# A change to a kernel

A Trainium2 kernel in raw Bass. Each change is traced through the code before it is run; then its result is given, and at the end why.

## The inputs

The reference program's inputs, by name, type and shape:

~~~text
L0_attn_x: float32 [4, 1024, 256]
L0_attn_qkv_w: float32 [256, 768]
L0_attn_qkv_b: float32 [768]
L0_attn_rq_w: float32 [256, 64]
L0_attn_rq_b: float32 [64]
L0_attn_rkv_w: float32 [256, 128]
L0_attn_rkv_b: float32 [128]
L0_attn_rout_w: float32 [64, 256]
L0_attn_rout_b: float32 [256]
L0_attn_out_w: float32 [256, 256]
L0_attn_out_b: float32 [256]
L0_attn_gl_w: float32 [16, 1]
L0_attn_gr_w: float32 [16, 1]
L0_ffn_attn_mask: bool [1024, 1024]
L0_ffn_Wg: float32 [256, 16]
L0_ffn_Wq: float32 [16, 256, 64]
L0_ffn_bq: float32 [16, 64]
L0_ffn_Wkv: float32 [16, 256, 128]
L0_ffn_bkv: float32 [16, 128]
L0_ffn_Wo: float32 [16, 64, 256]
L0_ffn_bo: float32 [256]
L0_ffn_ln_g: float32 [256]
L0_ffn_ln_b: float32 [256]
L0_c: float32 [4, 256]
L0_wmod: float32 [256, 1536]
~~~

## The kernel

This version passes the check below. Parts that the changes do not touch are left out, as marked.

~~~python
from contextlib import ExitStack
import concourse.bass as bass
from concourse import mybir
F32 = mybir.dt.float32
BF16 = mybir.dt.bfloat16
ALU = mybir.AluOpType
ACT = mybir.ActivationFunctionType
AX_X = mybir.AxisListType.X
B, S, D = 4, 1024, 256
P = 128
KC = D // P
H, HD = 16, 16
NB = S // P
NT = B * NB
LH, LT, LD = 4, 64, 64
CH = S // LT
CPB = P // CH
VC = HD + 2
NTERM = 6
KS = NTERM * HD
NP = H // 2
NG = H // 4
RING = 4
QG = P // 4
WIN = P + QG
S_HEADS = ((0, 3), (3, 6), (6, 9), (9, 12), (12, 14), (14, 16))
NS = len(S_HEADS)
LAST_ST, LAST_PV, LAST_MAX = 6, 0, 4
EPS = 1e-5
BIG = -1.0e9
Q_TERMS = (0, 0, 0, 1, 1, 2)
K_TERMS = (0, 1, 2, 0, 1, 0)
LEAD = 4
BASE = 6
Y_BASE = 3
SU_SILU, SU_MODT, SU_ROWS = 3, 9, 22
SU_PRE = SU_ROWS + 13
SU_ALL = SU_PRE + B // 2
SP_LOADED, SP_ZERO, SP_SCALED = 4, 10, 14
SP_ALL = SP_SCALED + B // 2
SA_EXP, SA_QK = 1, 3
C_ID, C_SM, C_SM0, C_RV = 0, P, P + 2 * QG, P + 2 * QG + P
C_RV1 = C_RV + 2 * LD
C_IND = C_RV1 + LD
C_VAL = C_IND + P
C_BRK = C_VAL + 1
C_BD = C_BRK + 1
LTX = LT + S // CH - CPB
C_END = C_BD + LH * LTX
R_V, R_RV = 0, D
R_G, R_B, R_O = R_RV + LD, R_RV + LD + D, R_RV + LD + 2 * D
R_GL, R_GR = R_O + D, R_O + D + HD
R_END = R_GR + HD
def build(nc, x, qk_b, sel, qkv_w, rq_w, rq_b, rkv_w, rk_b, rout_w, rout_b, out_w, c_t, wmod, rows, consts, out):
    ctx = ExitStack()
    with ctx:
        def sb(name, shape, dt=F32):
            return ctx.enter_context(nc.sbuf_tensor(name, shape, dt))
        def bank(name):
            return ctx.enter_context(nc.psum_tensor(name, [P, 512], F32))
        started = {"PE": [], "DVE": [], "ACT": [], "POOL": []}
        def sem(name):
            return ctx.enter_context(nc.semaphore(name))
        def counted(name, engine):
            s = sem(name)
            started[engine].append((s, BASE))
            return s
        x_all = sb("x_all", [P, NT * D])
        cst = sb("cst", [P, C_END])
        row = sb("row", [P, R_END])
        ident = cst[:, C_ID:C_ID + P]
# ... lines 72 to 76 left out
        bv = sb("bv", [P, H, HD + 1])
# ... lines 78 to 96 left out
        half = sb("half", [P, 1])
# ... lines 98 to 100 left out
        bqk = sb("bqk", [P, 2, KC])
        qkf = sb("qkf", [P, 2, KC, 2 * P])
        terms = sb("terms", [P, 2, 3, KC, 2 * P], BF16)
        qst = sb("qst", [P, 2, H, 2 * P], BF16)
        kst = sb("kst", [P, H, NB, P], BF16)
        vp = sb("vp", [P, RING, H, VC])
        rqT = sb("rqT", [P, 2, P])
        bd = sb("bd", [P, 2, LH * LT])
        rvb = sb("rvb", [P, LD])
        bvd = sb("bvd", [P, 2, 2, P])
        mtok = sb("mtok", [P, P], BF16)
        pr = sb("pr", [P, H, 2, P])
        oT = sb("oT", [P, 4 * P])
        lneg = sb("lneg", [P, LH])
        le = sb("le", [P, LH * LT])
# ... lines 116 to 139 left out
        h3 = h2a
        ux = sb("ux", [P, D])
        y = sb("y", [P, 2, D])
        wm = pr[:, 0:12, :, :].rearrange("p h a n -> p (h a n)").rearrange("p (k n) -> p k n", k=KC)
        gt = pr[:, 12:16, :, :].rearrange("p h a n -> p (h a n)")
        wv_in = y[:, :, :].rearrange("p a d -> p (a d)")
        wo_in = rem[:, 0:2, :, :].rearrange("p r h k -> p (r h k)")[:, 0:KC * D]
        p_a, p_qkv, p_misc = bank("p_a"), bank("p_qkv"), bank("p_misc")
        p_x = [bank("p_x0"), bank("p_x1")]
        p_y = [bank("p_y0"), bank("p_y1")]
        p_pv = bank("p_pv")
        mrow6 = x_all[0:B, 2 * NB * D:3 * NB * D].rearrange("p (j d) -> p j d", d=D)
        ga = x_all[:, 3 * NB * D:(3 * NB + B) * D]
        mod_rows = nc.dram_tensor("mod_rows", (6, B, D), F32, kind="Internal").ap()
        scr = [nc.dram_tensor(f"scr_{c}", (3 * KC, P, 2 * P), BF16, kind="Internal").ap() for c in "qk"]
        loaded_c, loaded_m, loaded_m2 = sem("loaded_c"), sem("loaded_m"), sem("loaded_m2")
        loaded_k, loaded_bd, loaded_w = sem("loaded_k"), sem("loaded_bd"), sem("loaded_w")
        rows_stored, loaded_g, loaded_t = sem("rows_stored"), sem("loaded_g"), sem("loaded_t")
        loaded_q, loaded_x0, loaded_x = sem("loaded_q"), sem("loaded_x0"), sem("loaded_x")
# ... lines 159 to 163 left out
        su_dve, su_act, su_pe, su_pool = sem("setup_dve"), sem("setup_act"), sem("setup_pe"), sem("setup_pool")
# ... lines 165 to 178 left out
        mT_psum, shift_ready = counted("mT_psum", "PE"), counted("shift_ready", "ACT")
        st_psum = [counted(f"st_psum{i}", "PE") for i in range(NP)]
        exp_done = [counted(f"exp_done{i}", "ACT") for i in range(NP)]
        masked = [counted(f"masked{g}", "POOL") for g in range(NG)]
        pv_psum = [counted(f"pv_psum{g}", "PE") for g in range(NG)]
# ... lines 184 to 187 left out
        loT_psum, loT_ready = counted("loT_psum", "PE"), counted("loT_ready", "ACT")
# ... lines 189 to 196 left out
        xb_ready = counted("xb_ready", "POOL")
        out_psum, x1_ready = counted("out_psum", "PE"), counted("x1_ready", "DVE")
# ... lines 199 to 204 left out
        def done(t):
            return min(t, NT - 1) + 1 + BASE
        def x_of(t):
            return x_all[:, t * D:(t + 1) * D]
        def per_batch(tile, t, width=D):
            return tile[:, (t // NB) * width:(t // NB + 1) * width]
        def heads(ap, k=HD):
            return ap.rearrange("p (h k) -> p h k", k=k)
        def bc(ap, n):
            return ap.unsqueeze(2).to_broadcast([ap.shape[0], ap.shape[1], n])
        def seen(t):
            return LT // 2 if t % NB < NB // 2 else LT
        def by_head(ap, t):
            return ap[:, 0:LH * seen(t)].rearrange("p (h l) -> p h l", h=LH)
        def pair_of(t):
            return t - t % 2
        def halves(t, per):
            return per * (t // 2 + 1 + Y_BASE)
        def q_of(t):
            return qst[:, t // 2 % 2, :, :].rearrange("p h (r n) -> p h r n", n=P)[:, :, t % 2, :]
        def scale_wo(eng, b, setup_sem):
            return eng.tensor_tensor(wo[:, b * KC * D:(b + 1) * KC * D].rearrange("p (k n) -> p k n", k=KC),
                                     wo_in.rearrange("p (k n) -> p k n", k=KC),
                                     ga[:, b * D:(b + 1) * D].unsqueeze(1).to_broadcast([P, KC, D]), ALU.mult)\
                      .then_inc(setup_sem, 1)
        block = ctx.enter_context(nc.Block())
        def stages_of(n):
            return "".join(c for c, t in zip("APQKSTCD", (n + LEAD, n + 3, n + 2, n + 1, n, n - 1, n - 2, n - 3)) if 0 <= t < NT)
        def run(slot):
            for n in range(NT + 3):
                slot(n, stages_of(n))
        def stored(t):
            return 16 * (t // 2 + 1 + Y_BASE)
        @block.sync
        def _(sp):
# ... lines 240 to 258 left out
            def store_rows():
                sp.wait_ge(su_dve, SU_ROWS)
                sp.dma_start(mod_rows.rearrange("j b d -> b j d"), mrow6[:, 0:6, :]).then_inc(rows_stored, 16)
                sp.wait_ge(rows_stored, 16)
                sp.dma_start(ga, mod_rows[0].rearrange("b d -> (b d)").partition_broadcast(P)).then_inc(loaded_g, 16)
                for j, tile in enumerate((obg, s1, c1, g3, b3)):
                    sp.dma_start(tile[:, :], mod_rows[1 + j].rearrange("b d -> (b d)").partition_broadcast(P))\
                      .then_inc(loaded_t, 16)
            def load_batch(b):
                if b > 1:
                    sp.wait_ge(su_dve, SU_ALL)
                    sp.wait_ge(su_pool, SP_ALL)
                sp.dma_start(x_all[:, b * NB * D:(b + 1) * NB * D].rearrange("p (t d) -> p t d", d=D),
                             x[b * NB:(b + 1) * NB].rearrange("t p d -> p t d")).then_inc(loaded_x, 16)
            def store_terms(r):
                half = r % 2
                sp.wait_ge(part3_ready, done(r))
                sp.wait_ge(stack_loaded[half], halves(r - 2, 16 * NTERM))
                sp.dma_start(scr[half].rearrange("t p n -> p t n"), terms[:, half, :, :, :].rearrange("p s b n -> p (s b) n"))\
                  .then_inc(terms_stored[half], 16)
            def load_stack(r):
                half = r % 2
                pair = pair_of(r)
                sp.wait_ge(terms_stored[half], halves(r, 16))
                sp.wait_ge(st_psum[LAST_ST], done(r - (7 if half else 3)))
                n = pair % NB
                for i in range(NTERM):
                    if half:
                        dst = kst[i * HD:(i + 1) * HD, :, n:n + 2, :].rearrange("d h r n -> d h (r n)")
                    else:
                        dst = qst[i * HD:(i + 1) * HD, n // 2 % 2, :, :]
                    s0 = (K_TERMS if half else Q_TERMS)[i] * KC
                    sp.dma_start(dst, scr[half][s0:s0 + KC].rearrange("b (h d) n -> d (b h) n", d=HD))\
                      .then_inc(stack_loaded[half], 16)
            def store(t):
                sp.wait_ge(y_ready, done(t))
                sp.dma_start(out[t],
                             y[:, t % 2, :]).then_inc(y_stored[t % 2], 16)
            def slot(t, stages):
                r, d = t + 2, t - 3
                Q, D_ = ("Q" in stages, "D" in stages)
                if Q:
                    store_terms(r)
                if Q and t % 2:
                    load_stack(r)
                if D_:
                    store(d)
                if Q and t % 2 == 0:
                    load_stack(r)
            for r in (0, 1):
                store_terms(r)
                load_stack(r)
            store_rows()
            for n in range(NT + 3):
                slot(n, stages_of(n))
                if n in (0, 2, 4):
                    load_batch(n // 2 + 1)
            for p in range(2):
                sp.wait_ge(y_stored[p], stored(NT - 2 + p))
        @block.gpsimd
        def _(pool):
# ... lines 320 to 332 left out
            def res1(t):
                pool.wait_ge(part1_ready, done(t))
                half = t % 2
                pool.tensor_tensor(qkf[:, half, :, :], qkf[:, half, :, :], terms[:, half, 0, :, :], ALU.subtract)\
                    .then_inc(res_ready, 1)
# ... lines 338 to 342 left out
            def mask(t, g):
                pool.wait_ge(exp_done[2 * g], done(t))
                pool.wait_ge(exp_done[2 * g + 1], done(t))
                own = pr[:, 4 * g:4 * g + 4, 1, :]
                ins = pool.affine_select(out=own, in_=own, compare_op=ALU.is_ge, fill=0.0, base=-1,
                                         pattern=[[0, 4], [1, P]], channel_multiplier=-1)
                if t % NB:
                    prev = pr[:, 4 * g:4 * g + 4, 0, :]
                    ins = pool.affine_select(out=prev, in_=prev, compare_op=ALU.is_ge, fill=0.0, base=-1,
                                             pattern=[[0, 4], [-P, P]], channel_multiplier=P + 1)
                ins.then_inc(masked[g], 1)
# ... lines 354 to 359 left out
            def rstd2_of(t):
                power(ve2, rstd2, ve2_ready, rstd2_ready, t)
            def rstd3_of(t):
                power(ve3, rstd3, ve3_ready, rstd3_ready, t)
# ... lines 364 to 369 left out
            def add_bias(t):
                pool.wait_ge(x1_ready, done(t - 1))
                if t == 0:
                    pool.wait_ge(loaded_t, 16 * 5)
                elif t % NB == 0:
                    pool.wait_ge(loaded_x, 16 * (t // NB))
                pool.tensor_tensor(xb[:, :], x_of(t), per_batch(obg, t), ALU.add).then_inc(xb_ready, 1)
            def add_u(t):
                pool.wait_ge(x1_ready, done(t))
                pool.wait_ge(y_ready, done(t - 1))
                pool.tensor_tensor(ux[:, :], x1[:, t % 2, :], per_batch(b3, t), ALU.add).then_inc(ux_ready, 1)
            def slot(t, stages):
                a, r, m, c, d = t + LEAD, t + 2, t - 1, t - 2, t - 3
                A, Q, T, C, D = ("A" in stages, "Q" in stages, "T" in stages, "C" in stages, "D" in stages)
                if Q:
                    res1(r)
                if A:
                    rstd1(a)
                if Q:
                    part3(r)
                if D:
                    add_u(d)
                if C:
                    add_bias(c)
                    difference(c)
                if D:
                    rstd2_of(d)
                if T:
                    mask(m, 0)
                    mask(m, 1)
                    mask(m, 2)
                if D:
                    rstd3_of(d)
                if T:
                    mask(m, 3)
# ... lines 405 to 421 left out
        def _(act):
# ... lines 423 to 443 left out
            def modulated(t):
                act.wait_ge(hT_psum, done(t))
                act.wait_ge(v_psum, done(t - 4))
                act.wait_ge(lat_psum, done(t - 4))
                act.wait_ge(qk_psum, done(t - 3))
                for k in range(KC):
                    ins = act.activation(hT[:, t % 4, k, :], p_a[:, k * P:(k + 1) * P], ACT.Identity,
                                         scale=mod_t[:, 8 * (t // NB) + k:8 * (t // NB) + k + 1],
                                         bias=mod_t[:, 8 * (t // NB) + KC + k:8 * (t // NB) + KC + k + 1])
                ins.then_inc(hT_ready, 1)
            def part1(t):
                half = t % 2
                act.wait_ge(qk_copied, done(t))
                act.wait_ge(terms_stored[half], halves(t - 2, 16))
                act.activation(terms[:, half, 0, :, :], qkf[:, half, :, :], ACT.Copy).then_inc(part1_ready, 1)
            def part2(t):
                half = t % 2
                act.wait_ge(res_ready, done(t))
                act.activation(terms[:, half, 1, :, :], qkf[:, half, :, :], ACT.Copy).then_inc(part2_ready, 1)
            def shift(t):
                act.wait_ge(mT_psum, done(t))
                act.wait_ge(st_psum[LAST_ST], done(t - 4))
                act.activation(q_of(t)[KS:KS + H, :, :], p_qkv[KS:KS + H, 0:P // 2].bitcast(BF16).unsqueeze(1).to_broadcast([H, H, P]),
                               ACT.Copy).then_inc(shift_ready, 1)
            def exps(t, i):
                act.wait_ge(st_psum[i], done(t))
                act.wait_ge(pv_psum[i // 2], done(t - 1))
                src = p_y[i % 2][:, :].rearrange("p (h a n) -> p h a n", h=2, a=2)
                if t % NB:
                    act.activation(pr[:, 2 * i:2 * i + 2, :, :], src, ACT.Exp).then_inc(exp_done[i], 1)
                else:
                    act.activation(pr[:, 2 * i:2 * i + 2, 1, :], src[:, :, 1, :], ACT.Exp).then_inc(exp_done[i], 1)
            def out_t(t):
                act.wait_ge(pv_psum[LAST_PV], done(t))
                act.wait_ge(o_psum, done(t - 1))
                act.activation(oT[:, :], p_pv[:, :], ACT.Copy).then_inc(oT_ready, 1)
            def lat_exp(t):
                act.wait_ge(lmx_ready, done(t))
                act.wait_ge(lp_ready, done(t - 1))
                for h in range(LH):
                    ins = act.activation(by_head(le, t)[:, h, :], by_head(p_a, t)[:, h, :], ACT.Exp, bias=lneg[:, h:h + 1],
                                         accum_out=lsum[:, h:h + 1])
                ins.then_inc(lexp_ready, 1)
# ... lines 487 to 491 left out
            def lat_oT(t):
                act.wait_ge(loT_psum, done(t))
                act.wait_ge(rem_psum, done(t - 1))
                act.activation(loT[0:LD, :], p_misc[0:LD, 0:P], ACT.Copy).then_inc(loT_ready, 1)
            def remote(t):
                act.wait_ge(rem_psum, done(t))
                act.wait_ge(mix_ready, done(t - RING))
                act.wait_ge(dif_ready, done(t - RING))
                act.activation(rem[:, t % RING, :, :].rearrange("p h k -> p (h k)"), p_qkv[:, 0:D + H], ACT.Copy)\
                   .then_inc(rem_ready, 1)
            def gate_tanh(t):
                act.wait_ge(dif_ready, done(t))
                act.wait_ge(tg_ready, done(t - 1))
                act.activation(th[:, :], dif[:, :, HD], ACT.Tanh, scale=0.5).then_inc(th_ready, 1)
            def mixed_t(t):
                act.wait_ge(mixT_psum, done(t))
                act.wait_ge(out_psum, done(t - 1))
                act.activation(mixT[:, :], p_misc[:, 0:D], ACT.Copy).then_inc(mixT_ready, 1)
            def slot(t, stages):
                a, r, m, c = t + LEAD, t + 2, t - 1, t - 2
                A, Q, S, T, C = ("A" in stages, "Q" in stages, "S" in stages, "T" in stages, "C" in stages)
                if Q:
                    part1(r)
                if C:
                    out_t(c)
                if Q:
                    part2(r)
                if T:
                    shift(m)
                    lat_oT(m)
                if S:
                    lat_exp(t)
                if T:
                    exps(m, 1)
                    exps(m, 0)
                if A:
                    modulated(a)
                if T:
                    exps(m, 2)
                    exps(m, 3)
                if C:
                    gate_tanh(c)
                if T:
                    remote(m)
                    exps(m, 5)
                    exps(m, 4)
                    exps(m, 7)
                    exps(m, 6)
                if C:
                    mixed_t(c)
                if S:
                    lat_pT(t)
# ... lines 544 to 556 left out
        def _(pe):
# ... lines 558 to 572 left out
            def ln_t(t):
                pe.wait_ge(xn_ready, done(t))
                pe.wait_ge(lexp_ready, done(t - LEAD))
                pe.wait_ge(hT_ready, done(t - 1))
                for k in range(KC):
                    ins = pe.transpose(p_a[:, k * P:(k + 1) * P], xn[:, t % 2, k * P:(k + 1) * P], ident)
                ins.then_inc(hT_psum, 1)
            def project_half(t):
                pair, half = pair_of(t), t % 2
                pe.wait_ge(hT_ready, done(pair + 1))
                pe.wait_ge(rem_ready, done(t - 4))
                pe.wait_ge(v_copied, done(t - 2))
                pe.wait_ge(qk_copied, done(t - 1))
                r = pair % 4
                for b in range(KC):
                    for k in range(KC):
                        ins = pe.matmul(p_qkv[:, 2 * b * P:2 * (b + 1) * P], wqk[:, k, half * D + b * P:half * D + (b + 1) * P],
                                        hT[:, r:r + 2, k, :], start=(k == 0), stop=(k == KC - 1))
                ins.then_inc(qk_psum, 1)
            def project_v(t):
                pe.wait_ge(hT_ready, done(t))
                pe.wait_ge(shift_ready, done(t - 2))
                pe.wait_ge(qk_copied, done(t + 1))
                for k in range(KC):
                    ins = pe.matmul(p_qkv[:, 0:H * (HD + 1)], hT[:, t % 4, k, :],
                                    wv[:, k, :, :].rearrange("p h k -> p (h k)"), start=(k == 0), stop=(k == KC - 1))
                ins.then_inc(v_psum, 1)
            def project_lat(t):
                pe.wait_ge(pooled_ready, done(t))
                pe.wait_ge(hT_ready, done(t + 3))
                w = seen(t)
                for k in range(KC):
                    pe.matmul(p_a[:, 0:P], wrq[:, k, :], hT[:, t % 4, k, :], start=(k == 0), stop=(k == KC - 1))
                for k in range(KC):
                    pe.matmul(p_a[:, 2 * P:2 * P + w], wrk[:, k, :], pooled[:, k, 0:w], start=(k == 0), stop=(k == KC - 1))
                for k in range(KC):
                    for j in range(0, P, w):
                        ins = pe.matmul(p_a[j:j + w, 3 * P:3 * P + LD], pooled[:, k, 0:w], wrv[:, k, :],
                                        start=(k == 0), stop=(k == KC - 1), tile_position=(0, j))
                ins.then_inc(lat_psum, 1)
            def scores(t, i):
                if i < 2 and t % 2 == 0:
                    for half in range(2):
                        pe.wait_ge(stack_loaded[half], halves(t + half, 16 * NTERM))
                pe.wait_ge(s_max[(i - 2) % NS], done(t if i >= 2 else t - 1))
                n = t % NB
                h0, h1 = S_HEADS[i]
                if n == 0:
                    own = p_x[i % 2][:, 0:(h1 - h0) * P].rearrange("p (h n) -> p h n", n=P)
                    pe.matmul(own, ident_bf[:, :], smask0[:, :].unsqueeze(1).to_broadcast([P, h1 - h0, P]), start=True, stop=True)
                    for h in range(h0, h1):
                        ins = pe.matmul(own[:, h - h0, :], q_of(t)[0:KS, h, :], kst[0:KS, h, n, :],
                                        start=False, stop=True, skip_group_check=True)
                else:
                    win = p_x[i % 2][:, 0:(h1 - h0) * WIN].rearrange("p (h n) -> p h n", n=WIN)
                    ends = win.rearrange("p h (e n) -> p h e n", n=QG)[:, :, 0:5:4, :]
                    for g in range(4):
                        pe.matmul(ends[g * QG:(g + 1) * QG], ident_bf[:, g * QG:(g + 1) * QG],
                                  edge[:, :].unsqueeze(1).to_broadcast([P, h1 - h0, 2 * QG]).rearrange("p h (e n) -> p h e n", n=QG),
                                  start=True, stop=True, tile_position=(0, g * QG))
                    for h in range(h0, h1):
                        keys = kst[0:KS, h, :, :].rearrange("p r n -> p (r n)")
                        for g in range(4):
                            at = n * P + g * QG - P
                            ins = pe.matmul(win[g * QG:(g + 1) * QG, h - h0, :], q_of(t)[0:KS, h, g * QG:(g + 1) * QG],
                                            keys[:, at:at + WIN], start=False, stop=True, skip_group_check=True,
                                            tile_position=(0, g * QG))
                ins.then_inc(s_psum[i], 1)
            def max_t(t):
                pe.wait_ge(s_max[LAST_MAX], done(t))
                pe.wait_ge(qk_copied, done(t + 3))
                pe.wait_ge(rem_ready, done(t - 1))
                pe.transpose(p_qkv[:, 0:P // 2].bitcast(BF16), mtok[:, :], ident_bf[:, :]).then_inc(mT_psum, 1)
            def scores_t(t, i):
                pe.wait_ge(shift_ready, done(t))
                pe.wait_ge(exp_done[(i - 2) % NP], done(t if i >= 2 else t - 1))
                n = t
                for h in (2 * i, 2 * i + 1):
                    at = (h % 2) * 2 * P
                    q = q_of(t)[0:KS + H, h, :]
                    if n % NB:
                        pe.matmul(p_y[i % 2][:, at:at + P], kst[0:KS + H, h, (n - 1) % NB, :], q, start=True, stop=True)
                    ins = pe.matmul(p_y[i % 2][:, at + P:at + 2 * P], kst[0:KS + H, h, n % NB, :], q,
                                    start=True, stop=True)
                ins.then_inc(st_psum[i], 1)
            def sum_v(t, g):
                pe.wait_ge(masked[g], done(t))
                pe.wait_ge(oT_ready, done(t - 1))
                n = t
                for a in range(0 if n % NB else 1, 2):
                    for j in range(4):
                        h = 4 * g + j
                        ins = pe.matmul(p_pv[32 * j:32 * j + VC, g * P:(g + 1) * P], vp[:, (n - 1 + a) % RING, h, :],
                                        pr[:, h, a, :], start=(a == 0 or n % NB == 0), stop=(a == 1),
                                        tile_position=(0, 32 * j))
                ins.then_inc(pv_psum[g], 1)
            def lat_scores(t):
                pe.wait_ge(rqT_ready, done(t))
                pe.wait_ge(lat_copied, done(t))
                pe.wait_ge(rvb_ready, done(t))
                pe.wait_ge(lpT_ready, done(t - 1))
                w = LH * seen(t)
                pe.matmul(p_a[:, 0:w], rqT[:, t % 2, :], bd[:, t % 2, 0:w],
                          start=True, stop=True).then_inc(ls_psum, 1)
            def lat_p_t(t):
                pe.wait_ge(lp_ready, done(t))
                pe.wait_ge(rqT_ready, done(t + 1))
                pe.wait_ge(lat_copied, done(t + 1))
                pe.wait_ge(rvb_ready, done(t + 1))
                for k in range(LH * seen(t) // P):
                    ins = pe.transpose(p_a[:, k * P:(k + 1) * P], lp[:, k * P:(k + 1) * P], ident)
                ins.then_inc(lpT_psum, 1)
            def lat_out_t(t):
                pe.wait_ge(lpT_ready, done(t))
                pe.wait_ge(bvd_ready, done(t))
                pe.wait_ge(x1_ready, done(t - 2))
                chunks = LH * seen(t) // P
                for k in range(chunks):
                    ins = pe.matmul(p_misc[:, 0:P], bvd[:, t % 2, k, :], lpT[:, k * P:(k + 1) * P],
                                    start=(k == 0), stop=(k == chunks - 1))
                ins.then_inc(loT_psum, 1)
            def lat_remote(t):
                pe.wait_ge(loT_ready, done(t))
                pe.wait_ge(v_copied, done(t + 2))
                pe.wait_ge(shift_ready, done(t))
                pe.matmul(p_qkv[:, 0:D + H], loT[:, :], wro[:, :, :].rearrange("p h k -> p (h k)"), start=True, stop=True).then_inc(rem_psum, 1)
            def out_tokens(t):
                pe.wait_ge(oT_ready, done(t))
                pe.wait_ge(loT_ready, done(t + 1))
                pe.wait_ge(x1_ready, done(t - 1))
                for g in range(4):
                    ins = pe.transpose(p_misc[:, g * P:(g + 1) * P], oT[:, g * P:(g + 1) * P], ident)
                ins.then_inc(o_psum, 1)
            def mixed_t(t):
                pe.wait_ge(mix_ready, done(t))
                pe.wait_ge(local_ready, done(t))
                for k in range(KC):
                    ins = pe.transpose(p_misc[:, k * P:(k + 1) * P], mix[:, k * P:(k + 1) * P], ident)
                ins.then_inc(mixT_psum, 1)
            def project_out(t):
                pe.wait_ge(mixT_ready, done(t))
                pe.wait_ge(su_dve, SU_ALL)
                pe.wait_ge(su_pool, SP_ALL)
                for k in range(KC):
                    ins = pe.matmul(p_misc[:, 0:D], mixT[:, k * P:(k + 1) * P],
                                    wo[:, (t // NB * KC + k) * D:(t // NB * KC + k + 1) * D],
                                    start=(k == 0), stop=(k == KC - 1))
                ins.then_inc(out_psum, 1)
            def slot(t, stages):
                a, h, k, m, c = t + LEAD, t + 3, t + 1, t - 1, t - 2
                A, PR, K, S, T, C = ("A" in stages, "P" in stages, "K" in stages, "S" in stages, "T" in stages, "C" in stages)
                if T:
                    max_t(m)
                if S:
                    scores(t, 1)
                    scores(t, 0)
                    lat_scores(t)
                if T:
                    lat_out_t(m)
                if S:
                    scores(t, 3)
                if K:
                    project_v(k)
                if T:
                    scores_t(m, 1)
                if C:
                    out_tokens(c)
                if T:
                    scores_t(m, 0)
                if S:
                    scores(t, 2)
                if A:
                    ln_t(a)
                if T:
                    lat_remote(m)
                if S:
                    scores(t, 5)
                if T:
                    scores_t(m, 3)
                    scores_t(m, 2)
                if K:
                    project_lat(k)
                if T:
                    scores_t(m, 5)
                    scores_t(m, 4)
                if PR:
                    project_half(h)
                if T:
                    scores_t(m, 7)
                    scores_t(m, 6)
                if S:
                    lat_p_t(t)
                    scores(t, 4)
                if C:
                    mixed_t(c)
                if T:
                    sum_v(m, 1)
                if C:
                    project_out(c)
                if T:
                    sum_v(m, 3)
                    sum_v(m, 2)
                    sum_v(m, 0)
            pe.wait_ge(su_dve, SU_MODT)
            b0, b1, b2, b3_ = 0, 1, 2, 3
            ln_t(b0)
# ... lines 779 to 795 left out
        def _(dve):
# ... lines 797 to 860 left out
                      dve.tensor_tensor(mrow6[:, 5, :], row[0:B, R_B:R_B + D], g[1], ALU.mult))
                assert count[0] == SU_ROWS
            def bn1(t):
                if t >= NB and t % NB == 0:
                    dve.wait_ge(loaded_x, 16 * (t // NB))
                dve.bn_stats(st[:, :], x_of(t)).then_inc(st1_ready, 1)
            def bn2(t):
                dve.wait_ge(x1_ready, done(t))
                dve.bn_stats(st2[:, :], x1[:, t % 2, :]).then_inc(st2_ready, 1)
# ... lines 870 to 878 left out
            def moments2(t):
                moments(st2_ready, st2, mv2, mv2_ready, t)
            def moments3(t):
                moments(st3_ready, st3, mv3, mv3_ready, t)
# ... lines 883 to 908 left out
                                  bc(bqk[:, half, :], 2 * P), ALU.add).then_inc(qk_copied, 1)
            def copy_v(t):
                dve.wait_ge(v_psum, done(t))
                dve.wait_ge(pv_psum[LAST_PV], done(t - 3))
                dve.tensor_tensor(vp[:, t % RING, :, 0:HD + 1], heads(p_qkv[:, 0:H * (HD + 1)], HD + 1), bv[:, :, :],
                                  ALU.add).then_inc(v_copied, 1)
            def copy_rq(t):
                dve.wait_ge(lat_psum, done(t))
                dve.wait_ge(ls_psum, done(t - 2))
                dve.tensor_scalar(rqT[0:LD, t % 2, :], p_a[0:LD, 0:P], brq[:, :], None, ALU.add).then_inc(rqT_ready, 1)
# ... lines 919 to 1010 left out
                dve.scalar_tensor_tensor(out=y[:, t % 2, :], in0=h3[:, :], scalar=rstd3[:, :], in1=ux[:, :],
                                         op0=ALU.mult, op1=ALU.add).then_inc(y_ready, 1)
            def slot(t, stages):
                a, h, k, m, c, d = t + LEAD, t + 3, t + 1, t - 1, t - 2, t - 3
                A, PR, K, S, T, C, D = ("A" in stages, "P" in stages, "K" in stages, "S" in stages, "T" in stages,
                                        "C" in stages, "D" in stages)
                if A:
                    bn1(a)
                if K:
# ... lines 1020 to 1149 left out
def kernel(**inputs):
# ... lines 1151 to 1175 left out
    args = [nc.dram_tensor(f"in_{k}", v.shape, mybir.dt.from_np(v.dtype), kind="ExternalInput").ap()
            for k, v in arrays.items()]
    out = nc.dram_tensor("out_y", (NT, P, D), F32, kind="ExternalOutput").ap()
# ... lines 1179 to 1182 left out
~~~

## The check

Each version is built for the chip and then run in the instruction-level simulator with its race detector on. The run must end, and the outputs must be finite and agree with the reference within bounds. A version can fail by a data race, a semaphore race, a deadlock, NaN or inf, wrong values, a read of memory that it has not written, or a refusal by the build. The simulator fills memory that was never written with NaN and refuses most reads of bytes that still belong to an earlier tile.

## Change 1, to the kernel above

~~~diff
--- before.py
+++ after.py
@@ -21,6 +21,9 @@
 NP = H // 2
 NG = H // 4
 RING = 4
+VRING = 5
+XRING = 2 * NB
+XC = NB // 2
 QG = P // 4
 WIN = P + QG
 S_HEADS = ((0, 3), (3, 6), (6, 9), (9, 12), (12, 14), (14, 16))
@@ -65,7 +68,7 @@
             s = sem(name)
             started[engine].append((s, BASE))
             return s
-        x_all = sb("x_all", [P, NT * D])
+        x_all = sb("x_all", [P, XRING * D])
         cst = sb("cst", [P, C_END])
         row = sb("row", [P, R_END])
         ident = cst[:, C_ID:C_ID + P]
@@ -101,15 +104,15 @@
         bqk = sb("bqk", [P, 2, KC])
         qkf = sb("qkf", [P, 2, KC, 2 * P])
         terms = sb("terms", [P, 2, 3, KC, 2 * P], BF16)
-        qst = sb("qst", [P, 2, H, 2 * P], BF16)
+        qst = sb("qst", [P, NB // 2, H, 2 * P], BF16)
         kst = sb("kst", [P, H, NB, P], BF16)
-        vp = sb("vp", [P, RING, H, VC])
+        vp = sb("vp", [P, VRING, H, VC])
         rqT = sb("rqT", [P, 2, P])
         bd = sb("bd", [P, 2, LH * LT])
         rvb = sb("rvb", [P, LD])
         bvd = sb("bvd", [P, 2, 2, P])
         mtok = sb("mtok", [P, P], BF16)
-        pr = sb("pr", [P, H, 2, P])
+        pr = sb("pr", [P, H, 3, P])
         oT = sb("oT", [P, 4 * P])
         lneg = sb("lneg", [P, LH])
         le = sb("le", [P, LH * LT])
@@ -140,16 +143,16 @@
         h3 = h2a
         ux = sb("ux", [P, D])
         y = sb("y", [P, 2, D])
-        wm = pr[:, 0:12, :, :].rearrange("p h a n -> p (h a n)").rearrange("p (k n) -> p k n", k=KC)
-        gt = pr[:, 12:16, :, :].rearrange("p h a n -> p (h a n)")
+        wm = pr[:, 0:8, :, :].rearrange("p h a n -> p (h a n)").rearrange("p (k n) -> p k n", k=KC)
+        gt = pr[:, 8:11, :, :].rearrange("p h a n -> p (h a n)")
         wv_in = y[:, :, :].rearrange("p a d -> p (a d)")
         wo_in = rem[:, 0:2, :, :].rearrange("p r h k -> p (r h k)")[:, 0:KC * D]
         p_a, p_qkv, p_misc = bank("p_a"), bank("p_qkv"), bank("p_misc")
         p_x = [bank("p_x0"), bank("p_x1")]
         p_y = [bank("p_y0"), bank("p_y1")]
         p_pv = bank("p_pv")
-        mrow6 = x_all[0:B, 2 * NB * D:3 * NB * D].rearrange("p (j d) -> p j d", d=D)
-        ga = x_all[:, 3 * NB * D:(3 * NB + B) * D]
+        mrow6 = x_all[0:B, NB * D:2 * NB * D].rearrange("p (j d) -> p j d", d=D)
+        ga = qst[:, NB // 2 - 1, :, :].rearrange("p h n -> p (h n)").bitcast(F32)[:, 0:B * D]
         mod_rows = nc.dram_tensor("mod_rows", (6, B, D), F32, kind="Internal").ap()
         scr = [nc.dram_tensor(f"scr_{c}", (3 * KC, P, 2 * P), BF16, kind="Internal").ap() for c in "qk"]
         loaded_c, loaded_m, loaded_m2 = sem("loaded_c"), sem("loaded_m"), sem("loaded_m2")
@@ -205,7 +208,7 @@
         def done(t):
             return min(t, NT - 1) + 1 + BASE
         def x_of(t):
-            return x_all[:, t * D:(t + 1) * D]
+            return x_all[:, t % XRING * D:(t % XRING + 1) * D]
         def per_batch(tile, t, width=D):
             return tile[:, (t // NB) * width:(t // NB + 1) * width]
         def heads(ap, k=HD):
@@ -221,7 +224,24 @@
         def halves(t, per):
             return per * (t // 2 + 1 + Y_BASE)
         def q_of(t):
-            return qst[:, t // 2 % 2, :, :].rearrange("p h (r n) -> p h r n", n=P)[:, :, t % 2, :]
+            return qst[:, t % NB // 2, :, :].rearrange("p h (r n) -> p h r n", n=P)[:, :, t % 2, :]
+        def has_next(t):
+            return t % NB < NB - 1
+        def q_and_next(t, h):
+            flat = qst[0:KS + H, :, :, :].rearrange("p b h n -> p (b h n)")
+            at = (t % NB // 2 * H + h) * 2 * P + t % 2 * P
+            if t % 2 == 0:
+                return flat[:, at:at + 2 * P].rearrange("p (r n) -> p r n", n=P)
+            step = 2 * H * P - P
+            if at + 2 * step <= NB * H * P:
+                return flat[:, at:at + 2 * step].rearrange("p (r n) -> p r n", r=2)[:, :, 0:P]
+            return flat[:, at - step + P:at + step + P].rearrange("p (r n) -> p r n", r=2)[:, :, step - P:step]
+        def own_and_next(t, h0, h1):
+            return pr[:, h0:h1, 0:2 + (t + 1) % 2:1 + (t + 1) % 2, :]
+        def prev_of(t, h0, h1):
+            return pr[:, h0:h1, 1 + t % 2, :]
+        def x_loads(t):
+            return 16 * (1 if t < XRING else (t - XRING) // XC + 2)
         def scale_wo(eng, b, setup_sem):
             return eng.tensor_tensor(wo[:, b * KC * D:(b + 1) * KC * D].rearrange("p (k n) -> p k n", k=KC),
                                      wo_in.rearrange("p (k n) -> p k n", k=KC),
@@ -229,9 +249,9 @@
                       .then_inc(setup_sem, 1)
         block = ctx.enter_context(nc.Block())
         def stages_of(n):
-            return "".join(c for c, t in zip("APQKSTCD", (n + LEAD, n + 3, n + 2, n + 1, n, n - 1, n - 2, n - 3)) if 0 <= t < NT)
+            return "".join(c for c, t in zip("APQKSMTCD", range(n + LEAD, n - 5, -1)) if 0 <= t < NT)
         def run(slot):
-            for n in range(NT + 3):
+            for n in range(NT + 4):
                 slot(n, stages_of(n))
         def stored(t):
             return 16 * (t // 2 + 1 + Y_BASE)
@@ -264,12 +284,14 @@
                 for j, tile in enumerate((obg, s1, c1, g3, b3)):
                     sp.dma_start(tile[:, :], mod_rows[1 + j].rearrange("b d -> (b d)").partition_broadcast(P))\
                       .then_inc(loaded_t, 16)
-            def load_batch(b):
-                if b > 1:
-                    sp.wait_ge(su_dve, SU_ALL)
-                    sp.wait_ge(su_pool, SP_ALL)
-                sp.dma_start(x_all[:, b * NB * D:(b + 1) * NB * D].rearrange("p (t d) -> p t d", d=D),
-                             x[b * NB:(b + 1) * NB].rearrange("t p d -> p t d")).then_inc(loaded_x, 16)
+            def load_second_batch():
+                sp.dma_start(x_all[:, NB * D:XRING * D].rearrange("p (t d) -> p t d", d=D),
+                             x[NB:XRING].rearrange("t p d -> p t d")).then_inc(loaded_x, 16)
+            def load_x(t0):
+                sp.wait_ge(xb_ready, done(t0 + XC - 1 - XRING))
+                at = t0 % XRING
+                sp.dma_start(x_all[:, at * D:(at + XC) * D].rearrange("p (t d) -> p t d", d=D),
+                             x[t0:t0 + XC].rearrange("t p d -> p t d")).then_inc(loaded_x, 16)
             def store_terms(r):
                 half = r % 2
                 sp.wait_ge(part3_ready, done(r))
@@ -280,13 +302,16 @@
                 half = r % 2
                 pair = pair_of(r)
                 sp.wait_ge(terms_stored[half], halves(r, 16))
-                sp.wait_ge(st_psum[LAST_ST], done(r - (7 if half else 3)))
+                sp.wait_ge(st_psum[LAST_ST], done(r - 7))
                 n = pair % NB
+                if r == NB - 2:
+                    sp.wait_ge(su_dve, SU_ALL)
+                    sp.wait_ge(su_pool, SP_ALL)
                 for i in range(NTERM):
                     if half:
                         dst = kst[i * HD:(i + 1) * HD, :, n:n + 2, :].rearrange("d h r n -> d h (r n)")
                     else:
-                        dst = qst[i * HD:(i + 1) * HD, n // 2 % 2, :, :]
+                        dst = qst[i * HD:(i + 1) * HD, n // 2, :, :]
                     s0 = (K_TERMS if half else Q_TERMS)[i] * KC
                     sp.dma_start(dst, scr[half][s0:s0 + KC].rearrange("b (h d) n -> d (b h) n", d=HD))\
                       .then_inc(stack_loaded[half], 16)
@@ -295,7 +320,7 @@
                 sp.dma_start(out[t],
                              y[:, t % 2, :]).then_inc(y_stored[t % 2], 16)
             def slot(t, stages):
-                r, d = t + 2, t - 3
+                r, d = t + 2, t - 4
                 Q, D_ = ("Q" in stages, "D" in stages)
                 if Q:
                     store_terms(r)
@@ -309,10 +334,13 @@
                 store_terms(r)
                 load_stack(r)
             store_rows()
-            for n in range(NT + 3):
+            for n in range(NT + 4):
                 slot(n, stages_of(n))
-                if n in (0, 2, 4):
-                    load_batch(n // 2 + 1)
+                if n == 0:
+                    load_second_batch()
+                t0 = n + 1 + NB
+                if t0 % XC == 0 and XRING <= t0 < NT:
+                    load_x(t0)
             for p in range(2):
                 sp.wait_ge(y_stored[p], stored(NT - 2 + p))
         @block.gpsimd
@@ -343,11 +371,11 @@
             def mask(t, g):
                 pool.wait_ge(exp_done[2 * g], done(t))
                 pool.wait_ge(exp_done[2 * g + 1], done(t))
-                own = pr[:, 4 * g:4 * g + 4, 1, :]
+                own = pr[:, 4 * g:4 * g + 4, 0, :]
                 ins = pool.affine_select(out=own, in_=own, compare_op=ALU.is_ge, fill=0.0, base=-1,
                                          pattern=[[0, 4], [1, P]], channel_multiplier=-1)
-                if t % NB:
-                    prev = pr[:, 4 * g:4 * g + 4, 0, :]
+                if has_next(t):
+                    prev = prev_of(t + 1, 4 * g, 4 * g + 4)
                     ins = pool.affine_select(out=prev, in_=prev, compare_op=ALU.is_ge, fill=0.0, base=-1,
                                              pattern=[[0, 4], [-P, P]], channel_multiplier=P + 1)
                 ins.then_inc(masked[g], 1)
@@ -371,15 +399,15 @@
                 pool.wait_ge(x1_ready, done(t - 1))
                 if t == 0:
                     pool.wait_ge(loaded_t, 16 * 5)
-                elif t % NB == 0:
-                    pool.wait_ge(loaded_x, 16 * (t // NB))
+                elif t >= NB and t % XC == 0:
+                    pool.wait_ge(loaded_x, x_loads(t))
                 pool.tensor_tensor(xb[:, :], x_of(t), per_batch(obg, t), ALU.add).then_inc(xb_ready, 1)
             def add_u(t):
                 pool.wait_ge(x1_ready, done(t))
                 pool.wait_ge(y_ready, done(t - 1))
                 pool.tensor_tensor(ux[:, :], x1[:, t % 2, :], per_batch(b3, t), ALU.add).then_inc(ux_ready, 1)
             def slot(t, stages):
-                a, r, m, c, d = t + LEAD, t + 2, t - 1, t - 2, t - 3
+                a, r, m, c, d = t + LEAD, t + 2, t - 2, t - 3, t - 4
                 A, Q, T, C, D = ("A" in stages, "Q" in stages, "T" in stages, "C" in stages, "D" in stages)
                 if Q:
                     res1(r)
@@ -462,17 +490,17 @@
                 act.activation(terms[:, half, 1, :, :], qkf[:, half, :, :], ACT.Copy).then_inc(part2_ready, 1)
             def shift(t):
                 act.wait_ge(mT_psum, done(t))
-                act.wait_ge(st_psum[LAST_ST], done(t - 4))
+                act.wait_ge(st_psum[LAST_ST], done(t - NB))
                 act.activation(q_of(t)[KS:KS + H, :, :], p_qkv[KS:KS + H, 0:P // 2].bitcast(BF16).unsqueeze(1).to_broadcast([H, H, P]),
                                ACT.Copy).then_inc(shift_ready, 1)
             def exps(t, i):
                 act.wait_ge(st_psum[i], done(t))
                 act.wait_ge(pv_psum[i // 2], done(t - 1))
                 src = p_y[i % 2][:, :].rearrange("p (h a n) -> p h a n", h=2, a=2)
-                if t % NB:
-                    act.activation(pr[:, 2 * i:2 * i + 2, :, :], src, ACT.Exp).then_inc(exp_done[i], 1)
+                if has_next(t):
+                    act.activation(own_and_next(t, 2 * i, 2 * i + 2), src, ACT.Exp).then_inc(exp_done[i], 1)
                 else:
-                    act.activation(pr[:, 2 * i:2 * i + 2, 1, :], src[:, :, 1, :], ACT.Exp).then_inc(exp_done[i], 1)
+                    act.activation(pr[:, 2 * i:2 * i + 2, 0, :], src[:, :, 0, :], ACT.Exp).then_inc(exp_done[i], 1)
             def out_t(t):
                 act.wait_ge(pv_psum[LAST_PV], done(t))
                 act.wait_ge(o_psum, done(t - 1))
@@ -508,35 +536,36 @@
                 act.wait_ge(out_psum, done(t - 1))
                 act.activation(mixT[:, :], p_misc[:, 0:D], ACT.Copy).then_inc(mixT_ready, 1)
             def slot(t, stages):
-                a, r, m, c = t + LEAD, t + 2, t - 1, t - 2
-                A, Q, S, T, C = ("A" in stages, "Q" in stages, "S" in stages, "T" in stages, "C" in stages)
+                a, r, m, n, c = t + LEAD, t + 2, t - 1, t - 2, t - 3
+                A, Q, S, M, T, C = ("A" in stages, "Q" in stages, "S" in stages, "M" in stages, "T" in stages, "C" in stages)
                 if Q:
                     part1(r)
                 if C:
                     out_t(c)
                 if Q:
                     part2(r)
-                if T:
+                if M:
                     shift(m)
                     lat_oT(m)
                 if S:
                     lat_exp(t)
                 if T:
-                    exps(m, 1)
-                    exps(m, 0)
+                    exps(n, 1)
+                    exps(n, 0)
                 if A:
                     modulated(a)
                 if T:
-                    exps(m, 2)
-                    exps(m, 3)
+                    exps(n, 2)
+                    exps(n, 3)
                 if C:
                     gate_tanh(c)
+                if M:
+                    remote(m)
                 if T:
-                    remote(m)
-                    exps(m, 5)
-                    exps(m, 4)
-                    exps(m, 7)
-                    exps(m, 6)
+                    exps(n, 5)
+                    exps(n, 4)
+                    exps(n, 7)
+                    exps(n, 6)
                 if C:
                     mixed_t(c)
                 if S:
@@ -644,26 +673,26 @@
                 pe.wait_ge(rem_ready, done(t - 1))
                 pe.transpose(p_qkv[:, 0:P // 2].bitcast(BF16), mtok[:, :], ident_bf[:, :]).then_inc(mT_psum, 1)
             def scores_t(t, i):
-                pe.wait_ge(shift_ready, done(t))
+                pe.wait_ge(shift_ready, done(t + 1 if has_next(t) else t))
                 pe.wait_ge(exp_done[(i - 2) % NP], done(t if i >= 2 else t - 1))
-                n = t
                 for h in (2 * i, 2 * i + 1):
                     at = (h % 2) * 2 * P
-                    q = q_of(t)[0:KS + H, h, :]
-                    if n % NB:
-                        pe.matmul(p_y[i % 2][:, at:at + P], kst[0:KS + H, h, (n - 1) % NB, :], q, start=True, stop=True)
-                    ins = pe.matmul(p_y[i % 2][:, at + P:at + 2 * P], kst[0:KS + H, h, n % NB, :], q,
-                                    start=True, stop=True)
+                    keys = kst[0:KS + H, h, t % NB, :]
+                    if has_next(t):
+                        ins = pe.matmul(p_y[i % 2][:, at:at + 2 * P].rearrange("p (r n) -> p r n", n=P), keys, q_and_next(t, h),
+                                        start=True, stop=True)
+                    else:
+                        ins = pe.matmul(p_y[i % 2][:, at:at + P], keys, q_of(t)[0:KS + H, h, :], start=True, stop=True)
                 ins.then_inc(st_psum[i], 1)
             def sum_v(t, g):
                 pe.wait_ge(masked[g], done(t))
                 pe.wait_ge(oT_ready, done(t - 1))
-                n = t
-                for a in range(0 if n % NB else 1, 2):
+                first = 0 if t % NB else 1
+                for a in range(first, 2):
                     for j in range(4):
                         h = 4 * g + j
-                        ins = pe.matmul(p_pv[32 * j:32 * j + VC, g * P:(g + 1) * P], vp[:, (n - 1 + a) % RING, h, :],
-                                        pr[:, h, a, :], start=(a == 0 or n % NB == 0), stop=(a == 1),
+                        ins = pe.matmul(p_pv[32 * j:32 * j + VC, g * P:(g + 1) * P], vp[:, (t - 1 + a) % VRING, h, :],
+                                        pr[:, h, 0, :] if a else prev_of(t, h, h + 1)[:, 0, :], start=(a == first), stop=(a == 1),
                                         tile_position=(0, 32 * j))
                 ins.then_inc(pv_psum[g], 1)
             def lat_scores(t):
@@ -719,60 +748,61 @@
                                     start=(k == 0), stop=(k == KC - 1))
                 ins.then_inc(out_psum, 1)
             def slot(t, stages):
-                a, h, k, m, c = t + LEAD, t + 3, t + 1, t - 1, t - 2
-                A, PR, K, S, T, C = ("A" in stages, "P" in stages, "K" in stages, "S" in stages, "T" in stages, "C" in stages)
-                if T:
+                a, h, k, m, n, c = t + LEAD, t + 3, t + 1, t - 1, t - 2, t - 3
+                A, PR, K, S, M, T, C = ("A" in stages, "P" in stages, "K" in stages, "S" in stages, "M" in stages, "T" in stages,
+                                       "C" in stages)
+                if M:
                     max_t(m)
                 if S:
                     scores(t, 1)
                     scores(t, 0)
                     lat_scores(t)
-                if T:
+                if M:
                     lat_out_t(m)
                 if S:
                     scores(t, 3)
                 if K:
                     project_v(k)
                 if T:
-                    scores_t(m, 1)
+                    scores_t(n, 1)
                 if C:
                     out_tokens(c)
                 if T:
-                    scores_t(m, 0)
+                    scores_t(n, 0)
                 if S:
                     scores(t, 2)
                 if A:
                     ln_t(a)
-                if T:
+                if M:
                     lat_remote(m)
                 if S:
                     scores(t, 5)
                 if T:
-                    scores_t(m, 3)
-                    scores_t(m, 2)
+                    scores_t(n, 3)
+                    scores_t(n, 2)
                 if K:
                     project_lat(k)
                 if T:
-                    scores_t(m, 5)
-                    scores_t(m, 4)
+                    scores_t(n, 5)
+                    scores_t(n, 4)
                 if PR:
                     project_half(h)
                 if T:
-                    scores_t(m, 7)
-                    scores_t(m, 6)
+                    scores_t(n, 7)
+                    scores_t(n, 6)
                 if S:
                     lat_p_t(t)
                     scores(t, 4)
                 if C:
                     mixed_t(c)
                 if T:
-                    sum_v(m, 1)
+                    sum_v(n, 1)
                 if C:
                     project_out(c)
                 if T:
-                    sum_v(m, 3)
-                    sum_v(m, 2)
-                    sum_v(m, 0)
+                    sum_v(n, 3)
+                    sum_v(n, 2)
+                    sum_v(n, 0)
             pe.wait_ge(su_dve, SU_MODT)
             b0, b1, b2, b3_ = 0, 1, 2, 3
             ln_t(b0)
@@ -861,8 +891,8 @@
                       dve.tensor_tensor(mrow6[:, 5, :], row[0:B, R_B:R_B + D], g[1], ALU.mult))
                 assert count[0] == SU_ROWS
             def bn1(t):
-                if t >= NB and t % NB == 0:
-                    dve.wait_ge(loaded_x, 16 * (t // NB))
+                if t >= NB and t % XC == 0:
+                    dve.wait_ge(loaded_x, x_loads(t))
                 dve.bn_stats(st[:, :], x_of(t)).then_inc(st1_ready, 1)
             def bn2(t):
                 dve.wait_ge(x1_ready, done(t))
@@ -909,8 +939,8 @@
                                   bc(bqk[:, half, :], 2 * P), ALU.add).then_inc(qk_copied, 1)
             def copy_v(t):
                 dve.wait_ge(v_psum, done(t))
-                dve.wait_ge(pv_psum[LAST_PV], done(t - 3))
-                dve.tensor_tensor(vp[:, t % RING, :, 0:HD + 1], heads(p_qkv[:, 0:H * (HD + 1)], HD + 1), bv[:, :, :],
+                dve.wait_ge(pv_psum[LAST_PV], done(t - 4))
+                dve.tensor_tensor(vp[:, t % VRING, :, 0:HD + 1], heads(p_qkv[:, 0:H * (HD + 1)], HD + 1), bv[:, :, :],
                                   ALU.add).then_inc(v_copied, 1)
             def copy_rq(t):
                 dve.wait_ge(lat_psum, done(t))
@@ -1011,9 +1041,8 @@
                 dve.scalar_tensor_tensor(out=y[:, t % 2, :], in0=h3[:, :], scalar=rstd3[:, :], in1=ux[:, :],
                                          op0=ALU.mult, op1=ALU.add).then_inc(y_ready, 1)
             def slot(t, stages):
-                a, h, k, m, c, d = t + LEAD, t + 3, t + 1, t - 1, t - 2, t - 3
-                A, PR, K, S, T, C, D = ("A" in stages, "P" in stages, "K" in stages, "S" in stages, "T" in stages,
-                                        "C" in stages, "D" in stages)
+                a, h, k, c, d = t + LEAD, t + 3, t + 1, t - 3, t - 4
+                A, PR, K, S, C, D = ("A" in stages, "P" in stages, "K" in stages, "S" in stages, "C" in stages, "D" in stages)
                 if A:
                     bn1(a)
                 if K:
~~~

### Trace

1. The hunks in order.
   - Constants: VRING=5, XRING=16, XC=4.
   - `x_all` shrinks from 32 to 16 tiles, `qst` grows from 2 to 4 pair blocks, `vp` to 5 slots, and `pr` to 3 planes per head.
   - `wm`, `gt`, `mrow6` and `ga` are re-aliased, and `x_of` becomes modular.
   - Helpers `q_of`, `q_and_next`, `own_and_next`, `prev_of` and `x_loads` are new or altered.
   - `stages_of` gains M (n-1). T becomes n-2, C n-3, D n-4, and the loops run NT+4 slots.
   - SP: `load_second_batch`, `load_x`, and new waits in `load_stack`.
   - Pool: mask planes, `loaded_x` counts, slot offsets.
   - ACT: `shift` wait, `exps` planes, slot split into M and T.
   - PE: `scores_t` uses own keys against two query tiles, `sum_v` uses new slots, slot split into M and T.
   - DVE: `bn1` count, `copy_v` wait and ring, slot offsets.

2. Stages. `"APQKSMTCD"` has 9 letters, and `range(n + LEAD, n - 5, -1)` gives n+4 down to n-4, also 9 values. At n=0, M, T, C and D are negative and absent. At n=35, only D=31 is left. The zip is right.

3. Does `q_and_next` address the right columns? The flat width is 4*16*256=16384. For t=1, h=0: at=128, step=3968, and the second run begins at 4096, which is block 1, head 0, row 0. That is tile 2. For t=5, h=15: at=(2*16+15)*256+128=12160, and at+7936 exceeds 16384, so the last branch is taken. It starts at 8320, takes 3840:3968 of each part, and so gives 12160 and 16128, whose run ends at 16256. That is tile 6, inside the buffer. The moving operand has 256 columns and the output lies in one bank, so the matmul is legal.

4. Can `qst` be overwritten early? `load_stack(r)` waits `st_psum[6]` at `done(r - 7)`. For r=8 that is tile 1, the last reader of block 0. For keys, r=9 waits for tile 2 while positions 0 and 1 are last read by `scores_t(1)` and by `scores(2)`, both ahead of `scores_t(2, 6)`. The Trainium skill, on TensorE, states that matmuls start and complete in program order, and PE issues i=7 before i=6. This closes.

5. `shift(t)` overwrites rows 96:112 of the tile t-8 and waits `done(t - NB)`. `scores_t(t)` waits `shift_ready` of t+1 when a next tile exists. In slot s, `scores_t(s-2)` needs `shift(s-1)`, which of PE's work in slot s needs only `max_t(s-1)` at its head. No cycle arises there.

6. `pr` planes: for t=0, `0:3:2` gives planes 0 and 2. `prev_of(1)` is plane 2. For t=1, `0:2:1` gives 0 and 1, and `prev_of(2)` is plane 1. `exps(t)` waits `pv_psum` of t-1, the last reader of both planes written. `mask(t)` touches plane 0 and `prev_of(t+1)`, matching. With t%8=0, `first`=1, so start and stop fall on a=1. Correct.

7. `vp`: slot t%5 held tile t-5, last read by `sum_v(t-4)` as the previous tile. `copy_v` waits `done(t - 4)`. Closed, as far as the printed lines go; how unseen `setup` fills column 17 is left out.

8. Aliases. `wm` has 8*3*128=3072 columns, as before (12*2*128). `gt` has 1152 where it had 1024; its users are left out. `mrow6` now overlaps batch 1 in `x_all`; `store_rows` waits `rows_stored` at 16 before SP issues `load_second_batch`, so the DMA read is complete. `ga` needs 1024 fp32 words of the 2048 in block 3; `load_stack(6)` waits `SU_ALL` and `SP_ALL` first. `shift(6)` follows `scores(6)`, which needs that stack. Closed.

9. Space: `x_all` -16384 bytes, `qst` +16384, `vp` +1152, `pr` +8192, net +9344 per partition. The total cannot be formed, since many allocations are left out.

10. C has moved one slot later against M. Do unchanged waits between these stages still have producers ahead of them? `lat_out_t(t)` is not in the diff and still has `pe.wait_ge(x1_ready, done(t - 2))`. PE's slot s calls it with m=s-1, so it waits for x1 of tile s-3. The C stage of slot s is now tile s-3. `project_out(c)`, the only increment of `out_psum` for that tile, stands later in the same PE slot.
    - Slot 1: `lat_out_t(0)` waits `x1_ready` >= 5; the semaphore starts at BASE=6. Passes.
    - Slot 2: `lat_out_t(1)` waits >= 6. Passes.
    - Slot 3: `lat_out_t(2)` waits >= 7, that is x1 of tile 0.
    - No earlier slot had C: slot 2 gives c=-1. `project_out(0)` comes in slot 3, after `lat_out_t(2)`.

11. Can `x1_ready` reach 7 without `project_out(0)`? The producer `first_residual` is left out. The printed uses fix its meaning: `x1_ready` is counted on DVE, `out_tokens(t)` waits `x1_ready` of t-1 before reusing `p_misc`, and `lat_out_t` waits it for the same bank. It thus signals that DVE has read the projection in `p_misc`, which exists only after `project_out`. DVE must therefore wait on PE, and PE stands in its in-order stream at `lat_out_t(2)`. In the old schedule, slot 3 had c=1 and tile 0 was C in slot 2, so the value 7 was on its way from the slot before.

12. Do others of this kind matter? `out_tokens(t)` waits `loT_ready` of t+1. In slot s that is tile s-2, while `lat_out_t(s-1)` has just written `p_misc[:, 0:P]` for ACT's `lat_oT(s-1)`. The transpose could overwrite the bank before that read. The first such pair is in slot 3, after the blocked wait, so it is not reached.

13. Remaining: `load_x(16)` at n=7 waits `xb_ready` of tile 3, and `load_x(20)` at n=11 shares `loaded_x` with it. The Trainium skill, on DMA, warns that two DMAs in flight on one semaphore can fill each other's count. This place also lies beyond slot 3. `remote(t)` waits `mix_ready` of t-4, in slot s tile s-5, an earlier C. Closed.

14. Ranking: the wait of step 10 blocks PE in slot 3 on every schedule, before the `p_misc` overlap and the `loaded_x` sharing. Less certain alternatives are a build refusal over space or `gt`'s width, both resting on left-out lines. The forecast is a deadlock: PE at `lat_out_t(2)` for x1 of tile 0, DVE for PE's `project_out(0)`.

Verdict before the run: it deadlocks (chance of passing: 4 in 100).

### Result

The version was refused by the build.

~~~text
ValueError: I-1824: sem-ge-imm wait on semaphore #166 (st_psum6) compares with -1, which the hardware reads as unsigned 4294967295. A wait value must be between 0 and 2147483647.
  line 1209, in kernel: r = run_bass_kernel_spmd(nc, [{f"in_{k}": v for k, v in arrays.items()}], core_ids=[0])
~~~

## Trying a fix

The message says that a wait on `st_psum6` compares with -1. `LAST_ST` is 6. ACT's `shift(t)` now waits `done(t - NB)`: at t=0 this is -8+1+6=-1, because `BASE`=6 covers offsets only down to -7. The change's new `t - NB` set it off; the old offset of -4 gave 3. The other printed offsets stay at 0 or above, `done(r - 7)` included. Only tiles from `NB` on reuse a query slot, so clamping the tile at -1 gives the start value 6. That is more local than a larger `BASE`. Steps 10 and 12 name two waits left behind when C moved: `lat_out_t` must name tile t-3 and `out_tokens` tile t+2. They are mended alongside.

~~~diff
--- before.py
+++ after.py
@@ -491,5 +491,5 @@
             def shift(t):
                 act.wait_ge(mT_psum, done(t))
-                act.wait_ge(st_psum[LAST_ST], done(t - NB))
+                act.wait_ge(st_psum[LAST_ST], done(max(t - NB, -1)))
                 act.activation(q_of(t)[KS:KS + H, :, :], p_qkv[KS:KS + H, 0:P // 2].bitcast(BF16).unsqueeze(1).to_broadcast([H, H, P]),
                                ACT.Copy).then_inc(shift_ready, 1)
@@ -715,5 +715,5 @@
                 pe.wait_ge(lpT_ready, done(t))
                 pe.wait_ge(bvd_ready, done(t))
-                pe.wait_ge(x1_ready, done(t - 2))
+                pe.wait_ge(x1_ready, done(t - 3))
                 chunks = LH * seen(t) // P
                 for k in range(chunks):
@@ -728,5 +728,5 @@
             def out_tokens(t):
                 pe.wait_ge(oT_ready, done(t))
-                pe.wait_ge(loT_ready, done(t + 1))
+                pe.wait_ge(loT_ready, done(t + 2))
                 pe.wait_ge(x1_ready, done(t - 1))
                 for g in range(4):
~~~

The smallest `shift` count becomes 6, which is legal. In slot s, `lat_out_t` waits for x1 of tile s-4, projected one slot earlier, and `out_tokens` waits until ACT has copied tile s-1 out of `p_misc`; that copy's matmul stands earlier in PE's stream. No storage is added. The chief risks are a stage wait in the left-out DVE lines and the `loaded_x` sharing of step 13, although the passing kernel already shared that semaphore. Chance of passing: 66 in 100.

The patched version passed the check.

The run confirms that the three edits together build and pass the check; the patched version was not run on a chip. The clamp cures the refusal and adds no order, since the start value 6 is met at once, so nothing is given up. The `lat_out_t` and `out_tokens` edits were not tested alone.

## Why change 1 failed

A wait value must not be negative, and a counted semaphore reaches back only as far as its starting count: `BASE` + 1 = 7 tiles before tile 0. The deeper `qst` raised the distance in `shift` to 8. Before the change the distance was 4, so the margin protected the line. Tiles 0 to 7 are the first tiles in their places in `qst` and have no score of an earlier tile to wait for.

On a chip. The build refuses this version, so no program exists and nothing reaches a chip.

The trace in hindsight. Step 5 quoted `done(t - NB)` and asked only about order and cycles. It assumed that a wait reaching before tile 0 is always met. Step 10 computed such early values for `x1_ready` (5 and 6), so the same sum here would have shown the fault before any order mattered.

The forecast deadlock of steps 10 and 11 was not run, since the build stopped first. It is likely real, although `first_residual` is left out. The patched version has neither that wait nor the `p_misc` overlap of step 12, but no run shows either fault alone. The sharing of `loaded_x` named in step 13 stays in it, and its passing run reported no race there.

To carry over. When a buffer gets more slots and a wait looks further back, compute the wait value for the first tile against the semaphore's starting count. Here a distance above `BASE` + 1 goes negative and needs a guard, a clamp or a larger `BASE`.
